# A change to a kernel

A Trainium2 kernel in raw Bass. Each change is traced through the code before it is run; then its result is given, and at the end why.

## The inputs

From the reference program:

~~~python
kernel_name = 'mk_cond_seq_d2_seqx_r8_71e28d'
~~~

The reference program's inputs, by name, type and shape:

~~~text
x: float32 [4, 256, 256]
cond_2048: float32 [4, 256]
mask_1x1xSxS_ff0: float32 [1, 1, 256, 256]
L0_cond_W_ada: float32 [512, 256]
L0_cond_b_ada: float32 [512]
L0_cond_Wq: float32 [256, 256]
L0_cond_Wkd: float32 [64, 256]
L0_cond_Wku: float32 [64, 64]
L0_cond_Wvu: float32 [64, 64]
L0_cond_Wo: float32 [256, 256]
L1_cond_Wqkv: float32 [768, 256]
L1_cond_q_bias: float32 [256]
L1_cond_v_bias: float32 [256]
L1_cond_scale_mul_log: float32 [1, 16, 1, 1]
L1_cond_Wproj: float32 [256, 256]
L1_cond_bproj: float32 [256]
L1_cond_Wada: float32 [1536, 256]
L1_cond_bada: float32 [1536]
L1_cond_Wfc1: float32 [1024, 256]
L1_cond_bfc1: float32 [1024]
L1_cond_Wfc2: float32 [256, 1024]
L1_cond_bfc2: float32 [256]
~~~

## The kernel

This version passes the check below. Parts that the changes do not touch are left out, as marked.

~~~python
import concourse.bass as bass
from concourse import mybir
from contextlib import ExitStack
B, T, C = 4, 256, 256
P = 128
NT, NC = T // P, C // P
H, D, HKV = 16, 16, 4
GROUP = 4
NG = H // GROUP
HID = 4 * C
NF = HID // P
SLOT = 64
STACK = 3 * D
KVW = HKV * D
QK0 = C + KVW
W0 = C + 2 * KVW
NEG = -1e30
LOWEST = -3e38
LN0_EPS, LN1_EPS = 1e-5, 1e-6
ADA0, ADA1 = 4, 8
NADA = ADA0 + ADA1
SB = 0
TB, NTB = 2, 3
OB = 5
MB = 6
PB = TB + 1
XB = 7
S_USES = (3, 4)
S_ALL = (S_USES[0] * NG, S_USES[1] * NG)
FILL_BLOCKS = (((0, 1), (2, 3), (8,), (4, 5), (6, 7), (12,)),
               ((0, 1), (8, 9), (2, 3), (10, 11), (4, 5), (12, 13), (6, 7), (14, 15)))
FILLS = (len(FILL_BLOCKS[0]), len(FILL_BLOCKS[1]))
FIRST_FILLS, FILLS_AHEAD = (3, 2), 5
FILL_BANK = (XB, SB + 1, XB, XB, XB, OB, XB, OB)
LAST_IN_PB = max(n for n in range(H) if TB + n % NTB == PB)
QKV_USES = (2, 3)
GB = (2, 3, 4, 6)
SEQ_P, SEQ_S = (11, 21, 1), 2
def build(nc, x, condT, w_adaT, w_ada1T, b_adaT, b_gamma, wqT, wkd, wkuvT, woT, wqkvT, q_bias, v_bias,
# ... lines 40 to 42 left out
    ALU, ACT, AX = mybir.AluOpType, mybir.ActivationFunctionType, mybir.AxisListType
    ctx = ExitStack()
    with ctx:
        def sb(name, shape, dt=f32):
            return ctx.enter_context(nc.sbuf_tensor(name, shape, dt))
        def sem(name):
            return ctx.enter_context(nc.semaphore(name))
        condT_sb = sb("condT_sb", [P, NC, B])
        w_ada_sb = sb("w_ada_sb", [P, NC, 2 * C])
        w_ada1_sb = sb("w_ada1_sb", [P, NC, 6 * C])
        b_ada_sb = sb("b_ada_sb", [P, NADA])
        b_gamma_sb = sb("b_gamma_sb", [P, 2 * C])
        w0_sb = sb("w0_sb", [P, NC, W0])
        wkd_sb = sb("wkd_sb", [64, C])
        wkuv_sb = sb("wkuv_sb", [64, 2 * KVW])
        wo_sb = sb("wo_sb", [P, NC, C])
        wqkv_sb = sb("wqkv_sb", [P, NC, 3 * C])
        wproj_sb = sb("wproj_sb", [P, NC, C])
        wfc1_sb = sb("wfc1_sb", [P, NC, HID])
        wfc2_sb = sb("wfc2_sb", [P, NF, C])
        bfc1_sb = sb("bfc1_sb", [P, NF])
        qv_bias_sb = sb("qv_bias_sb", [P, 2, C])
        out_bias_sb = sb("out_bias_sb", [P, 2, C])
        scale_sb = sb("scale_sb", [P, H])
        ident = sb("ident", [P, P])
        ident_b = sb("ident_b", [P, P], bf16)
        ident_r = sb("ident_r", [P, P], f32r)
        rope = sb("rope", [P, NT, 2, D])
        hide_f = sb("hide_f", [P, 2, 384])
        hide_q = sb("hide_q", [P, 384], bf16)
        hide_k = sb("hide_k", [P, 384], bf16)
        sel_f = sb("sel_f", [2 * GROUP, GROUP, P])
        sel = sb("sel", [2 * GROUP, GROUP, P], f32r)
        bias_f = sb("bias_f", [P, 2, NT, T])
        bias_hi = sb("bias_hi", [P, 2, NT, T], f32r)
        bias_lo = sb("bias_lo", [P, 2, NT, T], f32r)
        biased_f = sb("biased_f", [P, 2, NT, T])
        biased_rows = sb("biased_rows", [P, 1])
        ones = sb("ones", [P, 1])
        biased_flag = sb("biased_flag", [1, 1], mybir.dt.int32)
        silu_e = sb("silu_e", [P, NC, B])
        silu_d = sb("silu_d", [P, NC, B])
        silu_r = sb("silu_r", [P, NC, B])
        siluT = sb("siluT", [P, NC, B])
        silu_b = sb("silu_b", [P, NC, B, P])
        adaT = sb("adaT", [P, NADA, B])
        gamma = sb("gamma", [P, B, 2, C])
        sm_l = sb("sm_l", [P, H])
        sm = sb("sm", [P, H])
        xs = sb("xs", [P, B, NT, C])
        bg = sb("bg", [P, B, 2, C])
# ... lines 94 to 122 left out
        scaled = sb("scaled", [P, NT, C])
        gT = prob[:].rearrange("p a h q -> p (a h q)")[:, 0:NF * T].rearrange("p (f q) -> p f q", f=NF)
        ps = ctx.enter_context(nc.psum_tensor("ps", [P, 8, 512], f32))
        cond_in, consts_in, late_in = sem("cond_in"), sem("consts_in"), sem("late_in")
        silu_exp, silu_ready, sm_ready = sem("silu_exp"), sem("silu_ready"), sem("sm_ready")
        dve_setup, sm_min = sem("dve_setup"), sem("sm_min")
        setup_mm, setup_dve, pads_set = sem("setup_mm"), sem("setup_dve"), sem("pads_set")
        rows_counted, count_done, flag_ready = sem("rows_counted"), sem("count_done"), sem("flag_ready")
        x_first, x_rest = sem("x_first"), sem("x_rest")
        def per_layer(name, n=2):
            return [sem(f"{name}{L}") for L in range(n)]
# ... lines 134 to 148 left out
        bg_ready, xb_ready, scaled_ready = sem("bg_ready"), per_layer("xb_ready", 3), per_layer("scaled_ready", 3)
        fc1_done, gelu_done, fc2_done = sem("fc1_done"), sem("gelu_done"), sem("fc2_done")
        y_ready, y_stored = sem("y_ready"), sem("y_stored")
        COND_IN, CONSTS_IN, LATE_IN = 5 * 16, 11 * 16, 11 * 16
        block = ctx.enter_context(nc.Block())
        x_v = x.rearrange("b (t p) c -> b p t c", p=P)
        out_v = out.rearrange("b (t p) c -> b p t c", p=P)
        def wide(w):
            return w.rearrange("(k p) n -> p k n", p=P)
        def rows(v):
            return v.partition_broadcast(P)
        @block.sync
        def _(sp):
            sp.dma_start(condT_sb[:], condT.rearrange("(k p) b -> p k b", p=P)).then_inc(cond_in, 16)
            sp.dma_start(xs[:, 0], x_v[0]).then_inc(x_first, 16)
            sp.dma_start(ident[:], ident_d).then_inc(consts_in, 16)
            sp.dma_start(w_ada_sb[:], wide(w_adaT)).then_inc(cond_in, 16)
            sp.dma_start(w_ada1_sb[:], wide(w_ada1T)).then_inc(cond_in, 16)
            sp.dma_start(b_ada_sb[:], b_adaT).then_inc(cond_in, 16)
            sp.dma_start(b_gamma_sb[:], rows(b_gamma)).then_inc(cond_in, 16)
            sp.dma_start(wkd_sb[:], wkd).then_inc(consts_in, 16)
            sp.dma_start(wkuv_sb[:], wkuvT).then_inc(consts_in, 16)
            sp.dma_start(w0_sb[:, :, 0:C], wide(wqT)).then_inc(consts_in, 16)
            sp.dma_start(rope[:], rope_d.rearrange("(t p) a d -> p t a d", p=P)).then_inc(consts_in, 16)
            sp.dma_start(hide_f[:, 0, :], hide_q_d).then_inc(consts_in, 16)
            sp.dma_start(hide_f[:, 1, :], hide_k_d).then_inc(consts_in, 16)
            sp.dma_start(sel_f[:], sel_d).then_inc(consts_in, 16)
            sp.dma_start(wo_sb[:], wide(woT)).then_inc(consts_in, 16)
            sp.dma_start(bias_f[:, 0], bias_q.rearrange("(t p) k -> p t k", p=P)).then_inc(consts_in, 16)
            sp.dma_start(bias_f[:, 1], bias_k.rearrange("(t p) k -> p t k", p=P)).then_inc(consts_in, 16)
            sp.dma_start(xs[:, 1:B].rearrange("p b t c -> p (b t) c"),
                         x[1:B].rearrange("b (t p) c -> p (b t) c", p=P)).then_inc(x_rest, 16)
            with sp.Fori(0, B) as i:
                sp.wait_ge(y_ready, i * NT + NT)
                sp.dma_start(out_v[i], xs[:, i]).then_inc(y_stored, 16)
            sp.wait_ge(y_stored, B * 16)
        @block.gpsimd
        def _(pool):
            pool.memset(stack[:, :, :, STACK:SLOT], 0.0).then_inc(pads_set, 1)
            for v in vaug:
                pool.memset(v[:, :, :, D:2 * D], 1.0).then_inc(pads_set, 1)
            pool.memset(minus_half[:], -0.5).then_inc(pads_set, 1)
            pool.wait_ge(pads_set, 4)
            def make_rstd(u, L):
                pool.wait_ge(var_ready[L], u + 1)
                pool.tensor_tensor(rstd[:, u], var_eps[:, u], minus_half[:], ALU.pow).then_inc(rstd_ready[L], 1)
            def prepare(u, L, before=None):
                if L > 0:
                    pool.wait_ge(xn_ready[L], u * NT + NT)
                    pool.tensor_tensor(xs[:, u], xs[:, u], bg[:, u, L - 1].unsqueeze(1).to_broadcast([P, NT, C]),
                                       ALU.add).then_inc(xb_ready[L], 1)
                if L == 1:
                    for t in range(NT):
                        pool.wait_ge(raw_ready[1], u * QKV_USES[1] + t + 1)
                        pool.tensor_tensor(qk[:, t, 0:C], qk[:, t, 0:C], qv_bias_sb[:, 0], ALU.add)\
                            .then_inc(biased_ready, 1)
                        pool.wait_ge(biased_ready, u * NT + t + 1)
                        pool.tensor_tensor(qk_a[:, t, :], qk[:, t, :], qk[:, t, :], ALU.mult).then_inc(squares_ready, 1)
                if L < 2:
                    if L == 1:
                        for t in range(NT):
                            for part in range(2):
                                pool.wait_ge(stack_ready[1], u * 2 * NT + 2 * t + part + 1)
                                heads = stack[:, t, part * H:(part + 1) * H, :]
                                lo = heads[:, :, D:2 * D] if part == 0 else heads[:, :, 2 * D:3 * D]
                                pool.tensor_tensor(lo, qk_b[:, t, part * C:(part + 1) * C].rearrange("p (h d) -> p h d", d=D),
                                                   heads[:, :, 0:D], ALU.subtract).then_inc(lo_ready, 1)
                    pool.wait_ge(raw_ready[L], (u + 1) * QKV_USES[L])
                    if before is not None:
                        pool.wait_ge(av_done[before[0]], (before[1] + 1) * NG)
                    if L == 0:
                        v = vraw[:, :, 0:KVW].rearrange("p t (h d) -> p t h d", d=D)
                        pool.tensor_tensor(vaug[0][:, :, :, 0:D], v, vaug[0][:, :, :, D:2 * D], ALU.mult).then_inc(v_ready[0], 1)
                    else:
                        pool.tensor_tensor(vaug[1][:, :, :, 0:D], vraw[:].rearrange("p t (h d) -> p t h d", d=D),
                                           qv_bias_sb[:, 1].rearrange("p (h d) -> p h d", d=D).unsqueeze(1)
                                           .to_broadcast([P, NT, H, D]), ALU.add).then_inc(v_ready[1], 1)
            for b in range(B):
                make_rstd(b, 0)
            prepare(0, 0)
            pool.wait_ge(late_in, LATE_IN)
            pool.wait_ge(dve_setup, 13)
            for b in range(B):
                pool.tensor_tensor(bg[:, b], out_bias_sb[:], gamma[:, b], ALU.mult).then_inc(bg_ready, 1)
            prepare(1, 0, (0, 0))
            with pool.Fori(1, B - 1) as i:
                prepare(i + 1, 0, (0, i))
                make_rstd(i - 1, 1)
            pool.wait_ge(bg_ready, B)
            prepare(0, 1, (0, B - 1))
            make_rstd(B - 2, 1)
# ... lines 240 to 248 left out
                prepare(i + 1, 2)
        @block.scalar
        def _(act):
            act.dma_start(scale_sb[:], rows(scale_log)).then_inc(late_in, 16)
            act.dma_start(wqkv_sb[:, 0, :], wqkvT[0:P, :]).then_inc(late_in, 16)
            act.dma_start(wqkv_sb[:, 1, :], wqkvT[P:C, :]).then_inc(late_in, 16)
            act.dma_start(qv_bias_sb[:, 0], rows(q_bias)).then_inc(late_in, 16)
            act.dma_start(qv_bias_sb[:, 1], rows(v_bias)).then_inc(late_in, 16)
            act.dma_start(out_bias_sb[:, 0], rows(bproj)).then_inc(late_in, 16)
            act.dma_start(out_bias_sb[:, 1], rows(bfc2)).then_inc(late_in, 16)
            act.dma_start(wproj_sb[:], wide(wprojT)).then_inc(late_in, 16)
            act.dma_start(bfc1_sb[:], bfc1T).then_inc(late_in, 16)
            act.dma_start(wfc1_sb[:], wide(wfc1T)).then_inc(late_in, 16)
            act.dma_start(wfc2_sb[:], wide(wfc2T)).then_inc(late_in, 16)
            act.wait_ge(cond_in, COND_IN)
            nc.scalar.activation(silu_e[:], condT_sb[:], ACT.Exp, scale=-1.0).then_inc(silu_exp, 1)
            act.wait_ge(sm_min, 1)
            nc.scalar.activation(sm[:], sm_l[:], ACT.Exp).then_inc(sm_ready, 1)
            def modulate(u, L):
                act.wait_ge(xnT_done[L], u + 1)
                at_scale = (0, ADA0, ADA0 + 2)[L]
                at_shift = (2, ADA0 + 4, ADA0 + 6)[L]
# ... lines 271 to 274 left out
            def take_qkv(u, L, n):
                if n == QKV_USES[L] - 1 or L == 0:
                    if not isinstance(u, int) or u > 0:
                        act.wait_ge(v_ready[L], u)
                    elif L == 1:
                        act.wait_ge(v_ready[0], B)
                act.wait_ge(qkv_done[L], u * QKV_USES[L] + n + 1)
                if L == 0:
                    nc.scalar.activation(vraw[:, n, 0:KVW], ps[:, XB, QK0:W0], ACT.Copy)
# ... lines 284 to 294 left out
            def prepare(u, L):
                modulate(u, L)
                for n in range(QKV_USES[L]):
                    take_qkv(u, L, n)
                for n in range(FILLS_AHEAD):
                    take_fill(u, L, n)
            def take_projected(i, L):
                act.wait_ge(oc_done[L], i + 1)
                nc.scalar.activation(oT[:].rearrange("p c t -> p (c t)"), ps[:, MB, :],
                                     ACT.Copy).then_inc(oc_ready[L], 1)
# ... lines 305 to 348 left out
            def mlp(i, last):
                for f in range(NF):
                    act.wait_ge(fc1_done, i * NF + f + 1)
                    nc.scalar.activation(gT[:, f, :], ps[:, GB[f % len(GB)], 0:T], ACT.Gelu_apprx_tanh,
                                         bias=bfc1_sb[:, f:f + 1]).then_inc(gelu_done, 1)
                if not last:
                    modulate(i + 1, 2)
# ... lines 356 to 362 left out
                attention(i, 1, (1, i - 1), i + 1, 1)
            attention(B - 1, 1, (1, B - 2), 0, 2)
            take_projected(B - 1, 1)
            with act.Fori(0, B - 1) as i:
                mlp(i, False)
            mlp(B - 1, True)
        @block.vector
        def _(dve):
            def chain(sem, u, per):
                n = [0]
                def step(ins):
                    n[0] += 1
                    ins.then_inc(sem, 1)
                    dve.wait_ge(sem, u * per + n[0])
                def finish():
                    assert n[0] == per, (sem, n[0], per)
                return step, finish
            setup = [0]
            def done(ins):
                setup[0] += 1
                ins.then_inc(dve_setup, 1)
                dve.wait_ge(dve_setup, setup[0])
            dve.wait_ge(silu_exp, 1)
            done(nc.vector.tensor_scalar(silu_d[:], silu_e[:], 1.0, None, ALU.add))
            done(nc.vector.reciprocal(silu_r[:], silu_d[:]))
            done(nc.vector.tensor_tensor(siluT[:], condT_sb[:], silu_r[:], ALU.mult))
            nc.vector.tensor_copy(silu_b[:], siluT[:].unsqueeze(3).to_broadcast([P, NC, B, P])).then_inc(silu_ready, 1)
            dve.wait_ge(consts_in, CONSTS_IN)
            nc.vector.tensor_copy(ident_b[:], ident[:]).then_inc(setup_dve, 1)
            nc.vector.tensor_copy(ident_r[:], ident[:]).then_inc(setup_dve, 1)
            nc.vector.tensor_copy(hide_q[:], hide_f[:, 0, :]).then_inc(setup_dve, 1)
            nc.vector.tensor_copy(hide_k[:], hide_f[:, 1, :]).then_inc(setup_dve, 1)
            nc.vector.tensor_copy(sel[:], sel_f[:]).then_inc(setup_dve, 1)
            done(nc.vector.tensor_scalar(bias_f[:], bias_f[:], LOWEST, None, ALU.max))
            done(nc.vector.tensor_copy(bias_hi[:], bias_f[:]))
            nc.vector.tensor_tensor(bias_lo[:], bias_f[:], bias_hi[:].bitcast(f32), ALU.subtract).then_inc(setup_dve, 1)
            nc.vector.memset(ones[:], 1.0)
            done(nc.vector.tensor_scalar(biased_f[:], bias_f[:], 0.0, None, ALU.not_equal))
            nc.vector.tensor_reduce(biased_rows[:], biased_f[:].rearrange("p a t k -> p (a t k)"), AX.X,
                                    ALU.add).then_inc(rows_counted, 1)
            dve.wait_ge(late_in, LATE_IN)
            nc.vector.tensor_scalar(sm_l[:], scale_sb[:], 4.605170185988092, None, ALU.min).then_inc(sm_min, 1)
            dve.wait_ge(setup_mm, 1)
            done(nc.vector.tensor_tensor(adaT[:], ps[:, 0, 0:NADA * B].rearrange("p (a b) -> p a b", b=B),
                                         b_ada_sb[:].unsqueeze(2).to_broadcast([P, NADA, B]), ALU.add))
            for first, count in ((0, 2), (ADA0, 4)):
                done(nc.vector.tensor_scalar(adaT[:, first:first + count, :], adaT[:, first:first + count, :],
                                             1.0, None, ALU.add))
            dve.wait_ge(setup_mm, 2)
            nc.vector.tensor_copy(w0_sb[:, :, C:W0], ps[:, 1, 0:NC * 2 * KVW].rearrange("p (k n) -> p k n", k=NC))\
                .then_inc(setup_dve, 1)
            for b in range(B):
                dve.wait_ge(setup_mm, 3 + b)
                done(nc.vector.tensor_tensor(gamma[:, b].rearrange("p a c -> p (a c)"), ps[:, 2 + b, :],
                                             b_gamma_sb[:], ALU.add))
            dve.wait_ge(count_done, 1)
            nc.vector.tensor_scalar(biased_flag[:], ps[0:1, 6, 0:1], 1.0, None, ALU.min).then_inc(flag_ready, 1)
            dve.wait_ge(sm_ready, 1)
            dve.wait_ge(pads_set, 4)
            def norm_stats(u, L):
                step, finish = chain(stats_seq[L], u, SEQ_S)
                if L > 0:
                    dve.wait_ge(x_ready[L - 1], u * NT + NT)
                nc.vector.memset(wait_here[:], 0.0)
                for t in range(NT):
                    last = nc.vector.bn_stats(stats[:, t, :], xs[:, u, t, :])
                step(last)
                nc.vector.memset(wait_here[:], 0.0)
                for t in range(NT):
                    last = nc.vector.bn_aggr(mv[:, t, :], stats[:, t, :])
                step(last)
                nc.vector.tensor_copy(mean[:, u], mv[:, :, 0])
                nc.vector.tensor_scalar(var_eps[:, u], mv[:, :, 1], LN0_EPS if L == 0 else LN1_EPS, None,
                                        ALU.add).then_inc(var_ready[L], 1)
                finish()
            def norm_apply(u, L, step):
# ... lines 439 to 442 left out
                for t in range(NT):
                    nc.vector.tensor_scalar(xn[:, t, :], xs[:, u, t, :], mean[:, u, t:t + 1], rstd[:, u, t:t + 1],
                                            ALU.subtract, ALU.mult).then_inc(xn_ready[L], 1)
            def put_stack(step, source, dst, hi2, lo_at=None):
                hi = dst(0)
# ... lines 448 to 497 left out
            def maxima(i, L, g, uses):
                for n in uses:
                    s = S_USES[L] * g + n
                    dve.wait_ge(s_done[L], i * S_ALL[L] + s + 1)
                    heads, t, nh = score_use(L, g, n)
                    nc.vector.tensor_reduce(negmax[:, heads:heads + nh, t],
                                            ps[:, SB + s % 2, :].rearrange("p (h k) -> p h k", h=nh),
                                            AX.X, ALU.max, negate=True).then_inc(max_done[L], 1)
            def cut_maxima(i, L, g):
                dve.wait_ge(max_done[L], i * S_ALL[L] + S_USES[L] * (g + 1))
                nm = negmax[:, GROUP * g:GROUP * (g + 1), :].rearrange("p h t -> p t h")
                nc.vector.tensor_copy(m_parts[:, g, :, :, 0].bitcast(f32r), nm).then_inc(max_cut[L], 1)
                dve.wait_ge(max_cut[L], i * NG + g + 1)
                nc.vector.tensor_tensor(m_parts[:, g, :, :, 1], nm, m_parts[:, g, :, :, 0],
                                        ALU.subtract).then_inc(m_ready[L], 1)
            def divide(i, L, g):
                dve.wait_ge(otr_done[L], i * NG + g + 1)
                ov = ps[:, MB, 0:2 * P].rearrange("p (t h s) -> p t h s", t=NT, h=GROUP)
                nc.vector.reciprocal(den[:], ov[:, :, :, D]).then_inc(den_ready[L], 1)
                dve.wait_ge(den_ready[L], i * NG + g + 1)
                for t in range(NT):
                    og = o[:, t, g * GROUP * D:(g + 1) * GROUP * D]
                    ogv, ovv = og.rearrange("p (h d) -> p h d", d=D), ov[:, t, :, 0:D]
                    dv = den[:, t, :].unsqueeze(2).to_broadcast([P, GROUP, D])
                    if L == 1:
                        ogv = og.rearrange("p (b a d) -> p a b d", a=2, d=D)
                        ovv = ovv.rearrange("p (a b) d -> p a b d", a=2)
                        dv = den[:, t, :].rearrange("p (a b) -> p a b", a=2).unsqueeze(3).to_broadcast([P, 2, 2, D])
                    last = nc.vector.tensor_tensor(ogv, ovv, dv, ALU.mult)
                last.then_inc(o_ready[L], 1)
            def residual(i, L, bank):
                if L == 1:
                    dve.wait_ge(xb_ready[1], i + 1)
                dve.wait_ge(proj_done[L], i + 1)
                new = ps[:, bank, :].rearrange("p (t c) -> p t c", t=NT)
                if L == 1:
                    nc.vector.tensor_tensor(scaled[:], new, gamma[:, i, 0, :].unsqueeze(1).to_broadcast([P, NT, C]),
                                            ALU.mult).then_inc(scaled_ready[1], 1)
                    dve.wait_ge(scaled_ready[1], i + 1)
                    new = scaled[:]
                for t in range(NT):
                    nc.vector.tensor_tensor(xs[:, i, t, :], xs[:, i, t, :], new[:, t, :],
                                            ALU.add).then_inc(x_ready[L], 1)
            def prepare(u, L):
                step, finish = chain(pre_seq[L], u, SEQ_P[L])
                norm_apply(u, L, step)
                for t in range(NT):
                    rope_stack(u, t, step)
                finish()
            def attention(i, L, before, u, LN):
                pre, pre_finish = chain(pre_seq[LN], u, SEQ_P[LN])
                uses = S_USES[L]
                maxima(i, L, 1, range(0, 2))
                norm_apply(u, LN, pre)
                if before is not None:
                    divide(before[1], before[0], NG - 1)
                maxima(i, L, 1, range(2, uses))
                cut_maxima(i, L, 1)
                maxima(i, L, 2, range(uses))
                cut_maxima(i, L, 2)
                if LN == 0:
                    dve.wait_ge(fill_done[L], (i + 1) * FILLS[L])
                    rope_stack(u, 0, pre)
                if LN == 1:
# ... lines 562 to 579 left out
                    maxima(u, LN, 0, range(S_USES[LN]))
                    cut_maxima(u, LN, 0)
                divide(i, L, 2)
                if before is not None:
                    norm_stats(before[1], before[0] + 1)
            def mlp(i, last):
                if not last:
                    pre, pre_finish = chain(pre_seq[2], i + 1, SEQ_P[2])
                    norm_apply(i + 1, 2, pre)
                    pre_finish()
                dve.wait_ge(xb_ready[2], i + 1)
                for t in range(NT):
                    dve.wait_ge(fc2_done, i * NT + t + 1)
                    nc.vector.tensor_tensor(scaled[:, t, :], ps[:, SB + t, 0:C], gamma[:, i, 1, :], ALU.mult)\
                        .then_inc(scaled_ready[2], 1)
                    dve.wait_ge(scaled_ready[2], i * NT + t + 1)
                    nc.vector.tensor_tensor(xs[:, i, t, :], scaled[:, t, :], xs[:, i, t, :],
                                            ALU.add).then_inc(y_ready, 1)
            dve.wait_ge(x_first, 16)
            norm_stats(0, 0)
            prepare(0, 0)
            maxima(0, 0, 0, range(S_USES[0]))
            cut_maxima(0, 0, 0)
            dve.wait_ge(x_rest, 16)
            for b in range(1, B):
                norm_stats(b, 0)
            attention(0, 0, None, 1, 0)
            with dve.Fori(1, B - 1) as i:
                attention(i, 0, (0, i - 1), i + 1, 0)
            attention(B - 1, 0, (0, B - 2), 0, 1)
            attention(0, 1, (0, B - 1), 1, 1)
            with dve.Fori(1, B - 1) as i:
                attention(i, 1, (1, i - 1), i + 1, 1)
# ... lines 613 to 619 left out
        @block.tensor
        def _(pe):
            mm, tr = nc.tensor.matmul, nc.tensor.transpose
            pe.wait_ge(cond_in, COND_IN)
            pe.wait_ge(silu_ready, 1)
            for a in range(NADA):
                for k in range(NC):
                    if a < ADA0:
                        w, rhs = w_ada_sb[:, k, a * P:(a + 1) * P], condT_sb[:, k, :]
                    else:
                        col = 2 * C + (a - ADA0) * P
                        w, rhs = w_ada1_sb[:, k, col:col + P], siluT[:, k, :]
                    last = mm(ps[:, 0, a * B:(a + 1) * B], w, rhs, start=k == 0, stop=k == NC - 1)
            last.then_inc(setup_mm, 1)
            pe.wait_ge(consts_in, CONSTS_IN)
            for k in range(NC):
                last = mm(ps[:, 1, k * 2 * KVW:(k + 1) * 2 * KVW], wkd_sb[:, k * P:(k + 1) * P], wkuv_sb[:],
                          start=True, stop=True)
            last.then_inc(setup_mm, 1)
            for b in range(B):
                for k in range(NC):
                    last = mm(ps[:, 2 + b, :], silu_b[:, k, b, :], w_ada1_sb[:, k, 0:2 * C],
                              start=k == 0, stop=k == NC - 1)
                last.then_inc(setup_mm, 1)
            pe.wait_ge(rows_counted, 1)
            mm(ps[0:1, 6, 0:1], biased_rows[:], ones[:], start=True, stop=True).then_inc(count_done, 1)
            pe.wait_ge(setup_dve, 7)
            pe.wait_ge(late_in, LATE_IN)
            pe.wait_ge(dve_setup, 13)
            pe.wait_ge(flag_ready, 1)
            biased = nc.tensor.value_load(biased_flag[0:1, 0:1], min_val=0, max_val=1)
            def transposed_norm(u, L, before=None):
                if before is not None:
                    pe.wait_ge(fill_ready[before[0]], before[1] * FILLS[before[0]] + FILLS_AHEAD)
                for t in range(NT):
                    pe.wait_ge(xn_ready[L], u * NT + t + 1)
                    for c in range(NC):
                        last = tr(ps[:, XB, c * T + t * P:c * T + (t + 1) * P], xn[:, t, c * P:(c + 1) * P], ident[:])
                last.then_inc(xnT_done[L], 1)
# ... lines 659 to 799 left out
                last.then_inc(otr_done[L], 1)
            def prepare(u, L):
                transposed_norm(u, L)
                for n in range(QKV_USES[L]):
                    project_qkv(u, L, n)
                for n in range(FILLS_AHEAD):
                    transposed_stacks(u, L, n)
            def gathered_outputs(i, L):
                pe.wait_ge(o_ready[L], i * NG + NG)
                for c in range(NC):
                    for t in range(NT):
                        last = tr(ps[:, MB, c * T + t * P:c * T + (t + 1) * P], o[:, t, c * P:(c + 1) * P], ident[:])
                last.then_inc(oc_done[L], 1)
            def project_outputs(i, L, after=None):
# ... lines 814 to 825 left out
                last.then_inc(proj_done[L], 1)
            def attention(i, L, before, u, LN, masked=True, masked_next=True):
                uses = S_USES[L]
                for g in range(NG):
# ... lines 830 to 878 left out
            def mlp(i, last_one):
                pe.wait_ge(hT_ready[2], i * NC + NC)
                for f in range(NF):
                    if f >= len(GB):
                        pe.wait_ge(gelu_done, i * NF + f - len(GB) + 1)
                    for c in range(NC):
                        last = mm(ps[:, GB[f % len(GB)], 0:T], wfc1_sb[:, c, f * P:(f + 1) * P], hT[:, c, :],
                                  start=c == 0, stop=c == NC - 1)
                    last.then_inc(fc1_done, 1)
                if not last_one:
                    transposed_norm(i + 1, 2)
                else:
                    pe.wait_ge(scaled_ready[2], i * NT)
                for t in range(NT):
                    for f in range(NF):
                        if t == 0:
                            pe.wait_ge(gelu_done, i * NF + f + 1)
                        last = mm(ps[:, SB + t, 0:C], gT[:, f, t * P:(t + 1) * P], wfc2_sb[:, f, :],
                                  start=f == 0, stop=f == NF - 1)
                    last.then_inc(fc2_done, 1)
            prepare(0, 0)
            for n in range(S_USES[0]):
                scores(0, 0, 0, n, True)
            attention(0, 0, None, 1, 0)
            with pe.Fori(1, B - 1) as i:
                attention(i, 0, (0, i - 1), i + 1, 0)
            def layer1(masked):
                attention(B - 1, 0, (0, B - 2), 0, 1, True, masked)
                attention(0, 1, (0, B - 1), 1, 1, masked, masked)
                with pe.Fori(1, B - 1) as i:
# ... lines 909 to 928 left out
def kernel(x, cond_2048, mask_1x1xSxS_ff0, L0_cond_W_ada, L0_cond_b_ada, L0_cond_Wq, L0_cond_Wkd, L0_cond_Wku,
# ... lines 930 to 940 left out
    rope = np.zeros((T, 2, D), np.float32)
# ... lines 942 to 946 left out
    hide_q = np.concatenate([hide[0:P, 0:P], hide[P:T, :]], 1)
    hide_k = np.concatenate([hide.T[0:P, :], hide.T[P:T, P:T]], 1)
    sel = np.zeros((2 * GROUP, GROUP, P), np.float32)
# ... lines 950 to 983 left out
    aps = {n: nc.dram_tensor("in_" + n, a.shape, mybir.dt.from_np(a.dtype), kind="ExternalInput").ap()
           for n, a in arrays.items()}
    out = nc.dram_tensor("out_0", (B, T, C), mybir.dt.float32, kind="ExternalOutput").ap()
# ... lines 987 to 990 left out
~~~

## The check

Each version is built for the chip and then run in the instruction-level simulator with its race detector on. The run must end, and the outputs must be finite and agree with the reference within bounds. A version can fail by a data race, a semaphore race, a deadlock, NaN or inf, wrong values, a read of memory that it has not written, or a refusal by the build. The simulator fills memory that was never written with NaN and refuses most reads of bytes that still belong to an earlier tile.

## Change 1, to the kernel above

~~~diff
--- before.py
+++ after.py
@@ -51,7 +51,7 @@
         w_ada_sb = sb("w_ada_sb", [P, NC, 2 * C])
         w_ada1_sb = sb("w_ada1_sb", [P, NC, 6 * C])
         b_ada_sb = sb("b_ada_sb", [P, NADA])
-        b_gamma_sb = sb("b_gamma_sb", [P, 2 * C])
+        b_gamma_sb = sb("b_gamma_sb", [B, 2 * C])
         w0_sb = sb("w0_sb", [P, NC, W0])
         wkd_sb = sb("wkd_sb", [64, C])
         wkuv_sb = sb("wkuv_sb", [64, 2 * KVW])
@@ -84,9 +84,10 @@
         silu_d = sb("silu_d", [P, NC, B])
         silu_r = sb("silu_r", [P, NC, B])
         siluT = sb("siluT", [P, NC, B])
-        silu_b = sb("silu_b", [P, NC, B, P])
         adaT = sb("adaT", [P, NADA, B])
+        gamma_rows = sb("gamma_rows", [B, 2 * C])
         gamma = sb("gamma", [P, B, 2, C])
+        gamma_dram = nc.dram_tensor("gamma_dram", [B, 2 * C], f32, kind="Internal").ap()
         sm_l = sb("sm_l", [P, H])
         sm = sb("sm", [P, H])
         xs = sb("xs", [P, B, NT, C])
@@ -123,10 +124,13 @@
         scaled = sb("scaled", [P, NT, C])
         gT = prob[:].rearrange("p a h q -> p (a h q)")[:, 0:NF * T].rearrange("p (f q) -> p f q", f=NF)
         ps = ctx.enter_context(nc.psum_tensor("ps", [P, 8, 512], f32))
-        cond_in, consts_in, late_in = sem("cond_in"), sem("consts_in"), sem("late_in")
-        silu_exp, silu_ready, sm_ready = sem("silu_exp"), sem("silu_ready"), sem("sm_ready")
-        dve_setup, sm_min = sem("dve_setup"), sem("sm_min")
-        setup_mm, setup_dve, pads_set = sem("setup_mm"), sem("setup_dve"), sem("pads_set")
+        cond_in, ada0_in, ident_in, w0_in = sem("cond_in"), sem("ada0_in"), sem("ident_in"), sem("w0_in")
+        rope_in, ada1_in, hide_in, scale_in = sem("rope_in"), sem("ada1_in"), sem("hide_in"), sem("scale_in")
+        mask_in, late_in = sem("mask_in"), sem("late_in")
+        silu_exp, silu_ready, sm_ready, sm_min = sem("silu_exp"), sem("silu_ready"), sem("sm_ready"), sem("sm_min")
+        dve_setup, setup_mm, pads_set = sem("dve_setup"), sem("setup_mm"), sem("pads_set")
+        ada0_ready, w0_ready, consts_ready, ada1_ready = sem("ada0_ready"), sem("w0_ready"), sem("consts_ready"), sem("ada1_ready")
+        rows_ready, gamma_stored, gamma_in, mask_ready = sem("rows_ready"), sem("gamma_stored"), sem("gamma_in"), sem("mask_ready")
         rows_counted, count_done, flag_ready = sem("rows_counted"), sem("count_done"), sem("flag_ready")
         x_first, x_rest = sem("x_first"), sem("x_rest")
         def per_layer(name, n=2):
@@ -149,7 +153,7 @@
         bg_ready, xb_ready, scaled_ready = sem("bg_ready"), per_layer("xb_ready", 3), per_layer("scaled_ready", 3)
         fc1_done, gelu_done, fc2_done = sem("fc1_done"), sem("gelu_done"), sem("fc2_done")
         y_ready, y_stored = sem("y_ready"), sem("y_stored")
-        COND_IN, CONSTS_IN, LATE_IN = 5 * 16, 11 * 16, 11 * 16
+        ADA0_IN, W0_IN, ADA1_IN, HIDE_IN, MASK_IN, LATE_IN = 2 * 16, 3 * 16, 2 * 16, 3 * 16, 2 * 16, 11 * 16
         block = ctx.enter_context(nc.Block())
         x_v = x.rearrange("b (t p) c -> b p t c", p=P)
         out_v = out.rearrange("b (t p) c -> b p t c", p=P)
@@ -159,25 +163,35 @@
             return v.partition_broadcast(P)
         @block.sync
         def _(sp):
-            sp.dma_start(condT_sb[:], condT.rearrange("(k p) b -> p k b", p=P)).then_inc(cond_in, 16)
             sp.dma_start(xs[:, 0], x_v[0]).then_inc(x_first, 16)
-            sp.dma_start(ident[:], ident_d).then_inc(consts_in, 16)
-            sp.dma_start(w_ada_sb[:], wide(w_adaT)).then_inc(cond_in, 16)
-            sp.dma_start(w_ada1_sb[:], wide(w_ada1T)).then_inc(cond_in, 16)
-            sp.dma_start(b_ada_sb[:], b_adaT).then_inc(cond_in, 16)
-            sp.dma_start(b_gamma_sb[:], rows(b_gamma)).then_inc(cond_in, 16)
-            sp.dma_start(wkd_sb[:], wkd).then_inc(consts_in, 16)
-            sp.dma_start(wkuv_sb[:], wkuvT).then_inc(consts_in, 16)
-            sp.dma_start(w0_sb[:, :, 0:C], wide(wqT)).then_inc(consts_in, 16)
-            sp.dma_start(rope[:], rope_d.rearrange("(t p) a d -> p t a d", p=P)).then_inc(consts_in, 16)
-            sp.dma_start(hide_f[:, 0, :], hide_q_d).then_inc(consts_in, 16)
-            sp.dma_start(hide_f[:, 1, :], hide_k_d).then_inc(consts_in, 16)
-            sp.dma_start(sel_f[:], sel_d).then_inc(consts_in, 16)
-            sp.dma_start(wo_sb[:], wide(woT)).then_inc(consts_in, 16)
-            sp.dma_start(bias_f[:, 0], bias_q.rearrange("(t p) k -> p t k", p=P)).then_inc(consts_in, 16)
-            sp.dma_start(bias_f[:, 1], bias_k.rearrange("(t p) k -> p t k", p=P)).then_inc(consts_in, 16)
+            sp.dma_start(w_ada_sb[:], wide(w_adaT)).then_inc(ada0_in, 16)
+            sp.dma_start(w0_sb[:, :, 0:C], wide(wqT)).then_inc(w0_in, 16)
+            sp.dma_start(rope[:], rope_d.rearrange("(t p) a d -> p t a d", p=P)).then_inc(rope_in, 16)
+            sp.dma_start(w_ada1_sb[:], wide(w_ada1T)).then_inc(ada1_in, 16)
+            sp.dma_start(b_gamma_sb[:], b_gamma.partition_broadcast(B)).then_inc(ada1_in, 16)
+            sp.dma_start(hide_f[:, 0, :], hide_q_d).then_inc(hide_in, 16)
+            sp.dma_start(hide_f[:, 1, :], hide_k_d).then_inc(hide_in, 16)
+            sp.dma_start(sel_f[:], sel_d).then_inc(hide_in, 16)
             sp.dma_start(xs[:, 1:B].rearrange("p b t c -> p (b t) c"),
                          x[1:B].rearrange("b (t p) c -> p (b t) c", p=P)).then_inc(x_rest, 16)
+            sp.dma_start(bias_f[:, 0], bias_q.rearrange("(t p) k -> p t k", p=P)).then_inc(mask_in, 16)
+            sp.dma_start(bias_f[:, 1], bias_k.rearrange("(t p) k -> p t k", p=P)).then_inc(mask_in, 16)
+            sp.dma_start(wo_sb[:], wide(woT)).then_inc(late_in, 16)
+            sp.dma_start(wqkv_sb[:, 0, :], wqkvT[0:P, :]).then_inc(late_in, 16)
+            sp.dma_start(wqkv_sb[:, 1, :], wqkvT[P:C, :]).then_inc(late_in, 16)
+            sp.wait_ge(rows_ready, 1)
+            sp.dma_start(gamma_dram, gamma_rows[:]).then_inc(gamma_stored, 16)
+            sp.wait_ge(gamma_stored, 16)
+            sp.dma_start(gamma[:].rearrange("p b a c -> p (b a c)"),
+                         rows(gamma_dram.rearrange("b c -> (b c)"))).then_inc(gamma_in, 16)
+            sp.dma_start(qv_bias_sb[:, 0], rows(q_bias)).then_inc(late_in, 16)
+            sp.dma_start(qv_bias_sb[:, 1], rows(v_bias)).then_inc(late_in, 16)
+            sp.dma_start(out_bias_sb[:, 0], rows(bproj)).then_inc(late_in, 16)
+            sp.dma_start(out_bias_sb[:, 1], rows(bfc2)).then_inc(late_in, 16)
+            sp.dma_start(wproj_sb[:], wide(wprojT)).then_inc(late_in, 16)
+            sp.dma_start(bfc1_sb[:], bfc1T).then_inc(late_in, 16)
+            sp.dma_start(wfc1_sb[:], wide(wfc1T)).then_inc(late_in, 16)
+            sp.dma_start(wfc2_sb[:], wide(wfc2T)).then_inc(late_in, 16)
             with sp.Fori(0, B) as i:
                 sp.wait_ge(y_ready, i * NT + NT)
                 sp.dma_start(out_v[i], xs[:, i]).then_inc(y_stored, 16)
@@ -223,11 +237,12 @@
                         pool.tensor_tensor(vaug[1][:, :, :, 0:D], vraw[:].rearrange("p t (h d) -> p t h d", d=D),
                                            qv_bias_sb[:, 1].rearrange("p (h d) -> p h d", d=D).unsqueeze(1)
                                            .to_broadcast([P, NT, H, D]), ALU.add).then_inc(v_ready[1], 1)
-            for b in range(B):
+            make_rstd(0, 0)
+            prepare(0, 0)
+            for b in range(1, B):
                 make_rstd(b, 0)
-            prepare(0, 0)
             pool.wait_ge(late_in, LATE_IN)
-            pool.wait_ge(dve_setup, 13)
+            pool.wait_ge(gamma_in, 16)
             for b in range(B):
                 pool.tensor_tensor(bg[:, b], out_bias_sb[:], gamma[:, b], ALU.mult).then_inc(bg_ready, 1)
             prepare(1, 0, (0, 0))
@@ -249,18 +264,13 @@
                 prepare(i + 1, 2)
         @block.scalar
         def _(act):
-            act.dma_start(scale_sb[:], rows(scale_log)).then_inc(late_in, 16)
-            act.dma_start(wqkv_sb[:, 0, :], wqkvT[0:P, :]).then_inc(late_in, 16)
-            act.dma_start(wqkv_sb[:, 1, :], wqkvT[P:C, :]).then_inc(late_in, 16)
-            act.dma_start(qv_bias_sb[:, 0], rows(q_bias)).then_inc(late_in, 16)
-            act.dma_start(qv_bias_sb[:, 1], rows(v_bias)).then_inc(late_in, 16)
-            act.dma_start(out_bias_sb[:, 0], rows(bproj)).then_inc(late_in, 16)
-            act.dma_start(out_bias_sb[:, 1], rows(bfc2)).then_inc(late_in, 16)
-            act.dma_start(wproj_sb[:], wide(wprojT)).then_inc(late_in, 16)
-            act.dma_start(bfc1_sb[:], bfc1T).then_inc(late_in, 16)
-            act.dma_start(wfc1_sb[:], wide(wfc1T)).then_inc(late_in, 16)
-            act.dma_start(wfc2_sb[:], wide(wfc2T)).then_inc(late_in, 16)
-            act.wait_ge(cond_in, COND_IN)
+            act.dma_start(condT_sb[:], condT.rearrange("(k p) b -> p k b", p=P)).then_inc(cond_in, 16)
+            act.dma_start(b_ada_sb[:], b_adaT).then_inc(ada0_in, 16)
+            act.dma_start(ident[:], ident_d).then_inc(ident_in, 16)
+            act.dma_start(wkd_sb[:], wkd).then_inc(w0_in, 16)
+            act.dma_start(wkuv_sb[:], wkuvT).then_inc(w0_in, 16)
+            act.dma_start(scale_sb[:], rows(scale_log)).then_inc(scale_in, 16)
+            act.wait_ge(cond_in, 16)
             nc.scalar.activation(silu_e[:], condT_sb[:], ACT.Exp, scale=-1.0).then_inc(silu_exp, 1)
             act.wait_ge(sm_min, 1)
             nc.scalar.activation(sm[:], sm_l[:], ACT.Exp).then_inc(sm_ready, 1)
@@ -363,6 +373,7 @@
                 attention(i, 1, (1, i - 1), i + 1, 1)
             attention(B - 1, 1, (1, B - 2), 0, 2)
             take_projected(B - 1, 1)
+            act.wait_ge(late_in, LATE_IN)
             with act.Fori(0, B - 1) as i:
                 mlp(i, False)
             mlp(B - 1, True)
@@ -382,43 +393,48 @@
                 setup[0] += 1
                 ins.then_inc(dve_setup, 1)
                 dve.wait_ge(dve_setup, setup[0])
+            nc.vector.memset(ones[:], 1.0)
+            done(nc.vector.memset(adaT[:], 0.0))
             dve.wait_ge(silu_exp, 1)
             done(nc.vector.tensor_scalar(silu_d[:], silu_e[:], 1.0, None, ALU.add))
             done(nc.vector.reciprocal(silu_r[:], silu_d[:]))
-            done(nc.vector.tensor_tensor(siluT[:], condT_sb[:], silu_r[:], ALU.mult))
-            nc.vector.tensor_copy(silu_b[:], siluT[:].unsqueeze(3).to_broadcast([P, NC, B, P])).then_inc(silu_ready, 1)
-            dve.wait_ge(consts_in, CONSTS_IN)
-            nc.vector.tensor_copy(ident_b[:], ident[:]).then_inc(setup_dve, 1)
-            nc.vector.tensor_copy(ident_r[:], ident[:]).then_inc(setup_dve, 1)
-            nc.vector.tensor_copy(hide_q[:], hide_f[:, 0, :]).then_inc(setup_dve, 1)
-            nc.vector.tensor_copy(hide_k[:], hide_f[:, 1, :]).then_inc(setup_dve, 1)
-            nc.vector.tensor_copy(sel[:], sel_f[:]).then_inc(setup_dve, 1)
-            done(nc.vector.tensor_scalar(bias_f[:], bias_f[:], LOWEST, None, ALU.max))
-            done(nc.vector.tensor_copy(bias_hi[:], bias_f[:]))
-            nc.vector.tensor_tensor(bias_lo[:], bias_f[:], bias_hi[:].bitcast(f32), ALU.subtract).then_inc(setup_dve, 1)
-            nc.vector.memset(ones[:], 1.0)
-            done(nc.vector.tensor_scalar(biased_f[:], bias_f[:], 0.0, None, ALU.not_equal))
-            nc.vector.tensor_reduce(biased_rows[:], biased_f[:].rearrange("p a t k -> p (a t k)"), AX.X,
-                                    ALU.add).then_inc(rows_counted, 1)
-            dve.wait_ge(late_in, LATE_IN)
+            nc.vector.tensor_tensor(siluT[:], condT_sb[:], silu_r[:], ALU.mult).then_inc(silu_ready, 1)
+            dve.wait_ge(scale_in, 16)
             nc.vector.tensor_scalar(sm_l[:], scale_sb[:], 4.605170185988092, None, ALU.min).then_inc(sm_min, 1)
-            dve.wait_ge(setup_mm, 1)
-            done(nc.vector.tensor_tensor(adaT[:], ps[:, 0, 0:NADA * B].rearrange("p (a b) -> p a b", b=B),
-                                         b_ada_sb[:].unsqueeze(2).to_broadcast([P, NADA, B]), ALU.add))
-            for first, count in ((0, 2), (ADA0, 4)):
-                done(nc.vector.tensor_scalar(adaT[:, first:first + count, :], adaT[:, first:first + count, :],
-                                             1.0, None, ALU.add))
-            dve.wait_ge(setup_mm, 2)
-            nc.vector.tensor_copy(w0_sb[:, :, C:W0], ps[:, 1, 0:NC * 2 * KVW].rearrange("p (k n) -> p k n", k=NC))\
-                .then_inc(setup_dve, 1)
-            for b in range(B):
-                dve.wait_ge(setup_mm, 3 + b)
-                done(nc.vector.tensor_tensor(gamma[:, b].rearrange("p a c -> p (a c)"), ps[:, 2 + b, :],
-                                             b_gamma_sb[:], ALU.add))
-            dve.wait_ge(count_done, 1)
-            nc.vector.tensor_scalar(biased_flag[:], ps[0:1, 6, 0:1], 1.0, None, ALU.min).then_inc(flag_ready, 1)
-            dve.wait_ge(sm_ready, 1)
-            dve.wait_ge(pads_set, 4)
+            def take_ada(first, scales, end, bank, ready):
+                part = adaT[:, first:end, :]
+                done(nc.vector.tensor_tensor(part, ps[:, bank, first * B:end * B].rearrange("p (a b) -> p a b", b=B),
+                                             b_ada_sb[:, first:end].unsqueeze(2).to_broadcast([P, end - first, B]),
+                                             ALU.add))
+                nc.vector.tensor_scalar(adaT[:, first:scales, :], adaT[:, first:scales, :],
+                                        1.0, None, ALU.add).then_inc(ready, 1)
+                dve.wait_ge(ready, 1)
+            def take_w0():
+                dve.wait_ge(setup_mm, 2)
+                nc.vector.tensor_copy(w0_sb[:, :, C:W0], ps[:, 1, 0:NC * 2 * KVW].rearrange("p (k n) -> p k n", k=NC))\
+                    .then_inc(w0_ready, 1)
+            def constants():
+                dve.wait_ge(ident_in, 16)
+                dve.wait_ge(hide_in, HIDE_IN)
+                nc.vector.tensor_copy(ident_b[:], ident[:]).then_inc(consts_ready, 1)
+                nc.vector.tensor_copy(hide_q[:], hide_f[:, 0, :]).then_inc(consts_ready, 1)
+                nc.vector.tensor_copy(hide_k[:], hide_f[:, 1, :]).then_inc(consts_ready, 1)
+                nc.vector.tensor_copy(sel[:], sel_f[:]).then_inc(consts_ready, 1)
+            def take_ada1():
+                dve.wait_ge(ada1_in, ADA1_IN)
+                dve.wait_ge(setup_mm, 3)
+                nc.vector.tensor_tensor(gamma_rows[:], ps[0:B, 3, :], b_gamma_sb[:], ALU.add).then_inc(rows_ready, 1)
+                take_ada(ADA0, ADA0 + 4, NADA, 2, ada1_ready)
+            def mask_parts():
+                nc.vector.tensor_copy(ident_r[:], ident[:])
+                dve.wait_ge(mask_in, MASK_IN)
+                done(nc.vector.tensor_scalar(bias_f[:], bias_f[:], LOWEST, None, ALU.max))
+                done(nc.vector.tensor_copy(bias_hi[:], bias_f[:]))
+                nc.vector.tensor_tensor(bias_lo[:], bias_f[:], bias_hi[:].bitcast(f32), ALU.subtract).then_inc(mask_ready, 1)
+            def mask_count():
+                done(nc.vector.tensor_scalar(biased_f[:], bias_f[:], 0.0, None, ALU.not_equal))
+                nc.vector.tensor_reduce(biased_rows[:], biased_f[:].rearrange("p a t k -> p (a t k)"), AX.X,
+                                        ALU.add).then_inc(rows_counted, 1)
             def norm_stats(u, L):
                 step, finish = chain(stats_seq[L], u, SEQ_S)
                 if L > 0:
@@ -539,11 +555,21 @@
                     nc.vector.tensor_tensor(xs[:, i, t, :], xs[:, i, t, :], new[:, t, :],
                                             ALU.add).then_inc(x_ready[L], 1)
             def prepare(u, L):
+                norm_stats(u, L)
+                dve.wait_ge(ada0_in, ADA0_IN)
+                dve.wait_ge(setup_mm, 1)
+                take_ada(0, 2, ADA0, 0, ada0_ready)
+                take_w0()
                 step, finish = chain(pre_seq[L], u, SEQ_P[L])
                 norm_apply(u, L, step)
+                dve.wait_ge(rope_in, 16)
+                dve.wait_ge(pads_set, 4)
                 for t in range(NT):
                     rope_stack(u, t, step)
                 finish()
+                constants()
+                take_ada1()
+                dve.wait_ge(sm_ready, 1)
             def attention(i, L, before, u, LN):
                 pre, pre_finish = chain(pre_seq[LN], u, SEQ_P[LN])
                 uses = S_USES[L]
@@ -553,8 +579,12 @@
                     divide(before[1], before[0], NG - 1)
                 maxima(i, L, 1, range(2, uses))
                 cut_maxima(i, L, 1)
+                if before is None:
+                    norm_stats(2, 0)
                 maxima(i, L, 2, range(uses))
                 cut_maxima(i, L, 2)
+                if before is None:
+                    norm_stats(3, 0)
                 if LN == 0:
                     dve.wait_ge(fill_done[L], (i + 1) * FILLS[L])
                     rope_stack(u, 0, pre)
@@ -580,6 +610,9 @@
                     maxima(u, LN, 0, range(S_USES[LN]))
                     cut_maxima(u, LN, 0)
                 divide(i, L, 2)
+                if before is None:
+                    mask_parts()
+                    mask_count()
                 if before is not None:
                     norm_stats(before[1], before[0] + 1)
             def mlp(i, last):
@@ -596,16 +629,17 @@
                     nc.vector.tensor_tensor(xs[:, i, t, :], scaled[:, t, :], xs[:, i, t, :],
                                             ALU.add).then_inc(y_ready, 1)
             dve.wait_ge(x_first, 16)
-            norm_stats(0, 0)
             prepare(0, 0)
+            dve.wait_ge(x_rest, 16)
+            norm_stats(1, 0)
             maxima(0, 0, 0, range(S_USES[0]))
             cut_maxima(0, 0, 0)
-            dve.wait_ge(x_rest, 16)
-            for b in range(1, B):
-                norm_stats(b, 0)
             attention(0, 0, None, 1, 0)
             with dve.Fori(1, B - 1) as i:
                 attention(i, 0, (0, i - 1), i + 1, 0)
+            dve.wait_ge(count_done, 1)
+            nc.vector.tensor_scalar(biased_flag[:], ps[0:1, TB, 0:1], 1.0, None, ALU.min).then_inc(flag_ready, 1)
+            dve.wait_ge(gamma_in, 16)
             attention(B - 1, 0, (0, B - 2), 0, 1)
             attention(0, 1, (0, B - 1), 1, 1)
             with dve.Fori(1, B - 1) as i:
@@ -620,34 +654,31 @@
         @block.tensor
         def _(pe):
             mm, tr = nc.tensor.matmul, nc.tensor.transpose
-            pe.wait_ge(cond_in, COND_IN)
-            pe.wait_ge(silu_ready, 1)
-            for a in range(NADA):
+            def ada_product(first, end, w_sb, cond, bank, col):
+                for a in range(first, end):
+                    for k in range(NC):
+                        at = col + (a - first) * P
+                        last = mm(ps[:, bank, a * B:(a + 1) * B], w_sb[:, k, at:at + P], cond[:, k, :],
+                                  start=k == 0, stop=k == NC - 1)
+                return last
+            def setup_layer0():
+                pe.wait_ge(cond_in, 16)
+                pe.wait_ge(ada0_in, ADA0_IN)
+                ada_product(0, ADA0, w_ada_sb, condT_sb, 0, 0).then_inc(setup_mm, 1)
+                pe.wait_ge(w0_in, W0_IN)
                 for k in range(NC):
-                    if a < ADA0:
-                        w, rhs = w_ada_sb[:, k, a * P:(a + 1) * P], condT_sb[:, k, :]
-                    else:
-                        col = 2 * C + (a - ADA0) * P
-                        w, rhs = w_ada1_sb[:, k, col:col + P], siluT[:, k, :]
-                    last = mm(ps[:, 0, a * B:(a + 1) * B], w, rhs, start=k == 0, stop=k == NC - 1)
-            last.then_inc(setup_mm, 1)
-            pe.wait_ge(consts_in, CONSTS_IN)
-            for k in range(NC):
-                last = mm(ps[:, 1, k * 2 * KVW:(k + 1) * 2 * KVW], wkd_sb[:, k * P:(k + 1) * P], wkuv_sb[:],
-                          start=True, stop=True)
-            last.then_inc(setup_mm, 1)
-            for b in range(B):
+                    last = mm(ps[:, 1, k * 2 * KVW:(k + 1) * 2 * KVW], wkd_sb[:, k * P:(k + 1) * P], wkuv_sb[:],
+                              start=True, stop=True)
+                last.then_inc(setup_mm, 1)
+                pe.wait_ge(ident_in, 16)
+            def setup_layer1():
+                pe.wait_ge(silu_ready, 1)
+                pe.wait_ge(ada1_in, ADA1_IN)
+                ada_product(ADA0, NADA, w_ada1_sb, siluT, 2, 2 * C)
                 for k in range(NC):
-                    last = mm(ps[:, 2 + b, :], silu_b[:, k, b, :], w_ada1_sb[:, k, 0:2 * C],
+                    last = mm(ps[0:B, 3, :], siluT[:, k, :], w_ada1_sb[:, k, 0:2 * C],
                               start=k == 0, stop=k == NC - 1)
                 last.then_inc(setup_mm, 1)
-            pe.wait_ge(rows_counted, 1)
-            mm(ps[0:1, 6, 0:1], biased_rows[:], ones[:], start=True, stop=True).then_inc(count_done, 1)
-            pe.wait_ge(setup_dve, 7)
-            pe.wait_ge(late_in, LATE_IN)
-            pe.wait_ge(dve_setup, 13)
-            pe.wait_ge(flag_ready, 1)
-            biased = nc.tensor.value_load(biased_flag[0:1, 0:1], min_val=0, max_val=1)
             def transposed_norm(u, L, before=None):
                 if before is not None:
                     pe.wait_ge(fill_ready[before[0]], before[1] * FILLS[before[0]] + FILLS_AHEAD)
@@ -800,10 +831,14 @@
                 last.then_inc(otr_done[L], 1)
             def prepare(u, L):
                 transposed_norm(u, L)
+                pe.wait_ge(w0_ready, 1)
                 for n in range(QKV_USES[L]):
                     project_qkv(u, L, n)
+                setup_layer1()
                 for n in range(FILLS_AHEAD):
                     transposed_stacks(u, L, n)
+                pe.wait_ge(consts_ready, 4)
+                pe.wait_ge(ada1_ready, 1)
             def gathered_outputs(i, L):
                 pe.wait_ge(o_ready[L], i * NG + NG)
                 for c in range(NC):
@@ -896,12 +931,19 @@
                         last = mm(ps[:, SB + t, 0:C], gT[:, f, t * P:(t + 1) * P], wfc2_sb[:, f, :],
                                   start=f == 0, stop=f == NF - 1)
                     last.then_inc(fc2_done, 1)
+            setup_layer0()
             prepare(0, 0)
             for n in range(S_USES[0]):
                 scores(0, 0, 0, n, True)
             attention(0, 0, None, 1, 0)
+            pe.wait_ge(late_in, LATE_IN)
             with pe.Fori(1, B - 1) as i:
                 attention(i, 0, (0, i - 1), i + 1, 0)
+            pe.wait_ge(mask_ready, 1)
+            pe.wait_ge(rows_counted, 1)
+            mm(ps[0:1, TB, 0:1], biased_rows[:], ones[:], start=True, stop=True).then_inc(count_done, 1)
+            pe.wait_ge(flag_ready, 1)
+            biased = nc.tensor.value_load(biased_flag[0:1, 0:1], min_val=0, max_val=1)
             def layer1(masked):
                 attention(B - 1, 0, (0, B - 2), 0, 1, True, masked)
                 attention(0, 1, (0, B - 1), 1, 1, masked, masked)
~~~

### Trace

1. The diff in order.
   - `b_gamma_sb` shrinks to [B, 512] and `silu_b` goes. `gamma_rows` [4, 512] and the DRAM tensor `gamma_dram` come in.
   - `cond_in`, `consts_in` and `setup_dve` are split into finer semaphores, with new constants.
   - SP reorders its DMAs, takes over most of ACT's, and adds the `gamma_dram` round trip.
   - Pool delays `make_rstd(1..3, 0)` and waits on `gamma_in`.
   - ACT keeps six DMAs and waits on `late_in` before `mlp`.
   - DVE setup becomes helpers: `take_ada` (banks 0, 2), `take_w0` (bank 1), `constants`, `take_ada1` (banks 2, 3), `mask_parts`, `mask_count`. They are spread over `prepare` and `attention`, and the flag now reads bank TB = 2.
   - PE setup becomes `setup_layer0` and `setup_layer1`, with waits moved into `prepare`. The count matmul moves to bank 2 after layer 0's loop.

2. DMA counts.
   - `ada0_in`: `w_ada_sb`, `b_ada_sb` = 32.
   - `w0_in`: `wqT`, `wkd`, `wkuvT` = 48.
   - `ada1_in`: 32. `hide_in`: 48. `mask_in`: 32.
   - `late_in`: wo 1, wqkv 2, qv 2, out 2, wproj, bfc1, wfc1, wfc2 = 11, so 176.
   Every wait is for the full total, so no partial sum of concurrent DMAs can satisfy one.

3. Does the gamma round trip give the same values? The matmul has stationary `siluT[:, k, :]` [128, 4], moving operand [128, 512] and output `ps[0:B, 3, :]`, one bank. The bias add gives row b = gamma of batch b. `gamma_dram` flattens to b*512 + a*256 + c, which matches "p b a c". SP waits on `gamma_stored` at 16 before reading back, which the Trainium skill's DMA page requires of a dependent DMA. Values and order hold.

4. Can SP block itself? `rows_ready` comes from DVE's `take_ada1`, which needs `ada1_in` and `setup_mm` at 3. PE reaches 3 after `silu_ready` and `ada1_in`, whose DMAs precede SP's wait. `constants` needs `hide_in`, also earlier. Nothing on that path needs a DMA behind the wait. No cycle.

5. `setup_mm` goes 1 (ada), 2 (w0), 3 (gamma rows, after the ada1 products on PE in order). DVE waits for 1, 2, 3. Layer 0 product columns are 0..15 of bank 0. Layer 1's are a*B for a = 4..11, columns 16..47 of bank 2, which `take_ada` reads as 16:48. The added ones cover entries 0..1 and 4..7, as before. These values agree.

6. Reuse of the setup banks. Fill 1 uses bank 1, and PE waits for `w0_ready` first. Bank 0 was read before that on DVE, with a wait on `ada0_ready` between. Banks 2 and 3 are released by `ada1_ready`, which follows the bank 3 read on the strict FIFO DVE queue. Fills 0..4 use banks 7, 1, 7, 7, 7, clear of banks 2 and 3.

7. Pool order. `make_rstd(2, 0)` and `(3, 0)` wait for `var_ready[0]` 3 and 4, issued in DVE `attention(0, 0, None, 1, 0)` after the maxima of groups 1 and 2. `norm_apply(1, 0)` comes before them and needs only rstd 1. `take_qkv` for u = 1 needs `v_ready[0]` at 1, from Pool's `prepare(0, 0)`, ahead of the delayed calls. No cycle appears in the printed lines.

8. Who writes `ident_b` before PE first uses it? The only write is in `constants()`: `nc.vector.tensor_copy(ident_b[:], ident[:]).then_inc(consts_ready, 1)`. DVE `prepare(0, 0)` runs `rope_stack` for t = 0 and 1, then `finish()`, then `constants()`. PE `prepare(0, 0)` runs `transposed_stacks(u, L, n)` for n = 0..4 and only then `pe.wait_ge(consts_ready, 4)`. In the old code PE had waited for `setup_dve` at 7 before any of this.

9. Does `transposed_stacks` read `ident_b`? Its body is left out. The printed lines narrow the dtype of `stack`. Pool forms the low part as `qk_b` minus `heads[:, :, 0:D]`, so the first D columns hold a rounded high part and `stack` is narrower than fp32. Reading f32r as an arithmetic input elsewhere takes `.bitcast(f32)` (`bias_hi`), and `heads` is read with none. That points to bf16 stacks with three parts, matching bf16 `hide_q`. The bf16 identity is `ident_b`, so turning bf16 stacks on PE would naturally use it. The fp32 `ident` cannot be excluded without the body.

10. Could another wait order that read? `ident_in` covers only the DMA of `ident`. `w0_ready` precedes `constants()`. `setup_layer1()` waits for `silu_ready` and `ada1_in`, both independent of `constants()`. The stack semaphores come from `rope_stack`, ahead of the copy. Through fill 4, no printed wait on PE is fed by DVE's copy. If the body uses `ident_b`, write and read are unordered on every schedule. PE may even find the copy finished by time, since `ada1_in` delays it, yet no dependency exists.

11. `ident_r` is now written in `mask_parts`, before `mask_ready`, and PE waits for that before layer 1. `bias_hi` and `bias_lo` go the same way. `hide_q`, `hide_k` and `sel` precede the first `scores` through `consts_ready` at 4.

12. The count matmul writes `ps[0:1, TB, 0:1]` in bank 2 right after `attention(2, 0)`. Head n = 15 has 15 % 3 = 0, so it also sits in bank 2. `rows_counted` and `mask_ready` date from `attention(0, 0)` and say nothing about ACT's read of head 15. Whether PE has already waited for that read inside `attention` is in left-out lines. DVE's `divide` of group 3 runs in the next attention, so the question stays open. If unclosed, this too is an unordered PSUM access.

13. `flag_ready` cannot deadlock: DVE finishes its `Fori`, then meets `count_done`, which PE has issued. `value_load` follows `flag_ready`.

14. Weighing. Counts, shapes, the gamma path and bank release all hold. The `ident_b` read before `consts_ready` is met first and, if present, is certain on every schedule. Bank 2 is a later, possible fault. Both are unordered accesses, so the forecast is a data race, with doubt because both bodies are unseen.

Verdict before the run: it fails with a data race (chance of passing: 33 in 100).

### Result

The version passed the check.

## Why change 1 passed

A near version deadlocked:

~~~text
DeadlockException: Deadlock detected!
simulate(): machine quiescent with 26 timeline(s) still parked — deadlock:
  core 0 I-1142: parked on SemWait { wait: SyncWait { sync_type: semaphore, id: 170, ant_name: Some("s_done0"), wait_mode: sem_ge_imm, wait_value: Some(9), wait_reg: None }, receive_overhead_ns: 7 }
  core 0 I-117: parked on SemWait { wait: SyncWait { sync_type: semaphore, id: 142, ant_name: Some("var_ready0"), wait_mode: sem_ge_imm, wait_value: Some(4), wait_reg: None }, receive_overhead_ns: 35 }
[cut]
~~~

From that version to this one:

~~~diff
--- before.py
+++ after.py
@@ -238,7 +238,8 @@
                                            qv_bias_sb[:, 1].rearrange("p (h d) -> p h d", d=D).unsqueeze(1)
                                            .to_broadcast([P, NT, H, D]), ALU.add).then_inc(v_ready[1], 1)
-            for b in range(B):
+            make_rstd(0, 0)
+            prepare(0, 0)
+            for b in range(1, B):
                 make_rstd(b, 0)
-            prepare(0, 0)
             pool.wait_ge(late_in, LATE_IN)
             pool.wait_ge(gamma_in, 16)
~~~

The tightest place is Pool's start. After the change, DVE raises `var_ready[0]` to 3 and 4 only inside `attention(0, 0, None, 1, 0)`: `norm_stats(3, 0)` follows `maxima(i, L, 2, range(uses))`, whose last wait is `s_done[0]` at 3·2 + 2 + 1 = 9.

The near version ran `make_rstd` for b = 0 to 3 before `prepare(0, 0)`. Its message shows both ends: one instruction parked on `var_ready0` at 4, which is `make_rstd(3, 0)`, and one on `s_done0` at 9. Behind Pool's wait stood `prepare(0, 0)`, the only source of the first `v_ready[0]` increment. ACT's `take_qkv` for u = 1 waits for that value with `act.wait_ge(v_ready[L], u)`. The link from it to the ninth score is likely; the printed part of the message does not name it.

In this version `make_rstd(0, 0)` and `prepare(0, 0)` come first. `v_ready[0]` reaches 1 from the first values alone. Pool may then park on `var_ready[0]`: rstd 1 needs only `norm_stats(1, 0)`, issued before attention, and `prepare(1, 0, (0, 0))` comes later.

The rule comes from the code and the message: an in-order queue must not wait for a late count ahead of the work that count depends on.

On a chip. No chip run of this version is shown, and a pass in the simulator leaves that open.

The trace in hindsight. Step 7 visited the deciding place and closed it correctly, but gave it little weight. Step 9 went wrong. It inferred bf16 stacks because `heads[:, :, 0:D]` is read without a bitcast. `m_parts` disproves that inference: it is written through `.bitcast(f32r)` and read plainly in the next subtraction, so an fp32 tile can hold rounded high parts. The Trainium skill's PSUM page also says a transpose writes the input dtype uncast, while `ps` is f32, which favours fp32 stacks and another identity. `ident_b` stands beside the bf16 `hide_q` and `hide_k`, likely for the scores, and `pe.wait_ge(consts_ready, 4)` precedes those. Step 10's race was conditional on that guess: its reading of the printed waits is sound, but step 14 turned the condition into the forecast, and no race was found.

Step 12's bank 2 question is not a fault the detector found in this version; the printed lines alone do not close it. Step 1 says ACT "keeps six DMAs": only `scale_sb` was ACT's before, and five came from SP.

To carry over. When statistics move from setup into a later phase, check that no in-order queue waits for their last count before issuing work that phase needs. Do not infer a tile's dtype from a missing bitcast when another printed tile is cast on write and read plainly.
